# A change to a kernel

A Trainium2 kernel in raw Bass. Each change is traced through the code before it is run; then its result is given, and at the end why.

## The inputs

From the reference program:

~~~python
kernel_name = 'mk_prb_d1_jaxref_r8_658770'
_drawn_inputs = setup_inputs
def setup_inputs(seed: int=0):
    np.random.seed(seed)
    _w = jnp.asarray
    def _L0_attn_setup():
        import jax, jax.numpy as jnp
        import numpy as np
        import itertools
        B, T, C, H = (2, 256, 128, 8)
        HD = C // H
        def _head_dirs():
            signs = [-1.0, 1.0]
            tri = np.array(list(itertools.product(signs, repeat=3)), dtype=np.float32)
            tri = tri / np.linalg.norm(tri, axis=1, keepdims=True)
            return jnp.asarray(tri[:H])
        key = jax.random.key(seed)
        ks = jax.random.split(key, 5)
        w = lambda k, sh: jax.random.normal(k, sh, dtype=jnp.float32) * 0.02
        return {'x': jax.random.normal(ks[0], (B, T, C), dtype=jnp.float32), 'Wq': w(ks[1], (H * 3, C)), 'Wk': w(ks[2], (H * 3, C)), 'Wv': w(ks[3], (C, C)), 'Wo': w(ks[4], (C, C)), 'scale': jnp.asarray(1.0 / np.sqrt(3.0), dtype=jnp.float32)}
    _L0_attn_in = _L0_attn_setup()
    def _L0_ffn_setup():
        import jax, jax.numpy as jnp
        import numpy as np
        def _bitlinear(x, w_latent):
            scale = jax.lax.stop_gradient(jnp.clip(jnp.mean(jnp.abs(w_latent), axis=1, keepdims=True), 1e-05, None))
            tern = jnp.clip(jnp.round(w_latent / scale), -1.0, 1.0)
            w = w_latent + jax.lax.stop_gradient(tern - w_latent)
            return x @ (w * scale).T
        key = jax.random.key(seed)
        ks = jax.random.split(key, 6)
        dim, hidden, rank = (128, 512, 16)
        B, S = (4, 512)
        x = jax.random.normal(ks[0], (B, S, dim), dtype=jnp.float32)
        w_fc = 0.02 * jax.random.normal(ks[1], (hidden, dim), dtype=jnp.float32)
        w_proj = 0.02 * jax.random.normal(ks[2], (dim, hidden), dtype=jnp.float32)
        u = 0.02 * jax.random.normal(ks[3], (hidden, rank), dtype=jnp.float32)
        v = 0.02 * jax.random.normal(ks[4], (rank, dim), dtype=jnp.float32)
        fast_b = jax.random.normal(ks[5], (rank, rank), dtype=jnp.float32)
        gate = jnp.float32(0.05)
        return {'x': x, 'fast_b': fast_b, 'w_fc': w_fc, 'w_proj': w_proj, 'u': u, 'v': v, 'gate': gate}
    _L0_ffn_in = _L0_ffn_setup()
    _d = {'L0_attn_x': _L0_attn_in['x'], 'L0_attn_Wq': _L0_attn_in['Wq'], 'L0_attn_Wk': _L0_attn_in['Wk'], 'L0_attn_Wv': _L0_attn_in['Wv'], 'L0_attn_Wo': _L0_attn_in['Wo'], 'L0_attn_scale': _L0_attn_in['scale'], 'L0_ffn_fast_b': _L0_ffn_in['fast_b'], 'L0_ffn_w_fc': _L0_ffn_in['w_fc'], 'L0_ffn_w_proj': _L0_ffn_in['w_proj'], 'L0_ffn_u': _L0_ffn_in['u'], 'L0_ffn_v': _L0_ffn_in['v'], 'L0_ffn_gate': _L0_ffn_in['gate']}
    _x0 = _d['L0_attn_x']
    _d['L0_attn_x'] = jax.random.normal(jax.random.fold_in(jax.random.key(seed), 1), (2, 1024, 128), dtype=_x0.dtype)
    del _x0
    return _d
def setup_inputs(seed=0):
    import zlib
    import numpy as np
    out = dict(_drawn_inputs(seed))
    spreads = {}
    factors = {'L0_attn_Wq': 8.0,
     'L0_attn_Wk': 8.0,
     'L0_attn_Wv': 8.0,
     'L0_attn_Wo': 8.0,
     'L0_ffn_fast_b': 8.0,
     'L0_ffn_w_fc': 4.266,
     'L0_ffn_w_proj': 3.242,
     'L0_ffn_u': 8.0,
     'L0_ffn_v': 8.0}
    for name, (base, spread) in spreads.items():
        noise = np.random.default_rng([zlib.crc32(name.encode()), seed]).standard_normal(out[name].shape)
        drawn = base * np.exp(spread * noise) if base else spread * noise
        out[name] = jnp.asarray(drawn.astype(out[name].dtype))
    for name, factor in factors.items():
        out[name] = (out[name] * factor).astype(out[name].dtype)
    return out
~~~

## The kernel

This version passes the check below.

~~~python
import concourse.bass as bass
from concourse import mybir
from contextlib import ExitStack
import numpy as np
B, T, C, H = 2, 1024, 128, 8
HD = C // H
HID, RANK = 512, 16
P = 128
NT = B * T // P
TPB = T // P
HG = 4
G = H // HG
CH = 512
NCH = T // CH
TPC = CH // P
NC = B * G * NCH
HC = HID // P
FP = HC // 2
NPART = 3
NQ = 3 * H
MROW = 3 * NPART * NPART
NEG = -1.0e30
LN_EPS = 1e-05
MIN_SCALE = 1e-05
PSLOTS = 4
TICK, WARM = 3.41, 1.275
VB, AB = 3, 2
CID, CMASK, CSEL = 0, P, 2 * P
CDIR = CSEL + 8 * P
CONE = CDIR + NQ
CEND = CONE + 1
def constants():
    k = np.zeros((P, CEND), np.float32)
    k[:, CID:CID + P] = np.eye(P)
    k[:, CMASK:CMASK + P] = np.where(np.arange(P)[None, :] > np.arange(P)[:, None], NEG, 0.0)
    for g in range(G):
        for j in range(HG):
            for i in range(NPART):
                for n in range(NPART):
                    for d in range(3):
                        col = 32 * j + 3 * (NPART * i + n) + d
                        comp = 3 * (HG * g + j) + d
                        for side, part, row in ((0, i, comp), (1, n, NQ + comp)):
                            low = part == 2
                            at = CSEL + ((2 * side + low) * G + g) * P + col
                            k[row if low else row + 64 * part, at] = 1.0
    signs = np.array([[-1.0 if not (h >> (2 - d)) & 1 else 1.0 for d in range(3)] for h in range(H)], np.float32)
    dirs = signs / np.linalg.norm(signs, axis=1, keepdims=True)
    for h in range(H):
        k[3 * h:3 * h + 3, CDIR + 3 * h:CDIR + 3 * h + 3] = np.outer(dirs[h], dirs[h])
    for j in range(HG):
        k[32 * j + MROW:32 * j + MROW + NPART, CONE] = 1.0
    return k
def coords(c):
    return c // (G * NCH), c // NCH % G, c % NCH
def max_units(c):
    chunk = coords(c)[2]
    units = []
    for i in range(TPC * chunk, TPC * (chunk + 1)):
        for half in range(chunk + 1):
            keys = min(CH, P * (i + 1) - CH * half)
            heads = CH // keys
            units += [(i, half, h, heads, keys) for h in range(0, HG, heads)]
    return units
def steps(c):
    chunk = coords(c)[2]
    out = []
    for j in range(TPC * (chunk + 1)):
        first = max(0, P * (j - TPC * chunk))
        out.append((j, first, CH - first))
    return out
STEP0 = [sum(len(steps(k)) for k in range(c)) for c in range(NC + 1)]
LAST = B * NCH - 1
def quarter(b, chunk):
    return b * NCH + chunk
def spec(item):
    kind, c = item[0], item[1]
    behind = [(kind, c - 1)] if kind in ("var", "std", "xn", "xT", "qk", "mid", "low", "v") and c else []
    if kind == "x":
        return 0, None, "dma", 3.4 + 0.9 * c, []
    if kind in ("mix", "casts"):
        return 0, None, "dve", {"mix": 0.2, "casts": 1.1}[kind], [("x", 3)]
    if kind == "weights":
        return {"wqk": (0.4, "v", "dve", 0.15, [("mix", 0)]), "wvo": (0.3, "v", "dve", 0.4, []),
                "lora_u": (0.3, "v", "dve", 0.6, []), "lora_b": (0.9, "v", "dve", 0.6, [("weights", "lora_u")]),
                "w1": (1.8, "v", "dve", 0.6, [("weights", "lora_b"), ("ternary", 0)]),
                "w2": (0.3, "v", "dve", 0.6, [("ternary", 1)])}[c]
    if kind == "ternary":
        return 0, None, "pool", 5.0, [("signs", c)]
    if kind == "signs":
        return 0, None, "dve", 2.5, [("weights", "wvo")]
    if kind == "var":
        return 0, None, "dve", 1.6, [("x", c)] + behind
    if kind == "std":
        return 0, None, "act", 0.3, [("var", c)] + behind
    if kind == "xn":
        return 0, None, "dve", 2.1, [("std", c)] + behind
    if kind == "xT":
        return 0.22, "a", "act", 0.5, [("xn", c)] + behind
    if kind == "qk":
        return 0.86, "v", "dve", 1.2, [("xT", c), ("weights", "wqk")] + behind + \
            ([("mid", c - 2), ("low", c - 2)] if c >= 2 else [])
    if kind == "mid":
        return 0, None, "act", 0.5, [("qk", c)] + behind
    if kind == "low":
        return 0, None, "dve", 0.6, [("mid", c)] + behind
    if kind == "sel":
        return 0.86, "a", "act", 1.05, [("low", c), ("casts", 0)]
    if kind == "v":
        return 0.86, "a", "act", 0.5, [("xT", c), ("weights", "wvo")] + behind
    if kind == "load":
        b, g = c // G, c % G
        deps = [("sel", quarter(b, item[2]), g)]
        if c >= G:
            old = (c - G) * NCH + NCH - 1
            deps.append(("st", old, len(steps(old)) - 1, 1))
        return 0, None, "dma", 4.0, deps
    if kind == "ffn":
        return 1.72, "a", "act", 0.93, [("weights", "w1"), ("xT", c // FP)]
    if kind == "square":
        return 0, None, "pool", 2.4, [("ffn", c)]
    if kind == "y0":
        return 0.88, "a" if item[2] == 0 else None, None, 0, \
            [("weights", "w2")] + [("square", c * FP + j) for j in range(FP)]
    if kind == "y":
        if c == LAST:
            return 0.9, None, "dve", 0.65, [("oB", c)] + [("y0", c, n) for n in range(TPC)]
        return 4.5, "v", "dve", 0.65, [("oB", c), ("weights", "w2")] + [("square", c * FP + j) for j in range(FP)]
    if kind == "oB":
        return 0.22, "v", "dve", 0.6, [("oT", (c // NCH * G + G - 1) * NCH + c % NCH)]
    b, g, chunk = coords(c)
    if kind == "max":
        i, half, h, heads, keys = max_units(c)[item[2]]
        deps = [("load", b * G + g, chunk), ("casts", 0)] + ([("prep", c - 2)] if c >= 2 else [])
        return heads * (keys / 2400 + 0.003), "v", "dve", 0.075 * (heads if half == chunk else 1) + heads * keys / 960, deps
    if kind == "top":
        return 0, None, "dve", 0.15, [("max", c, len(max_units(c)) - 1)]
    if kind == "prep":
        return 0, None, "pool", 1.3, [("top", c)]
    if kind == "maxT":
        return 0.22, "v", "dve", 0.6, [("prep", c)]
    if kind == "st":
        step, pair = item[2:]
        n, cols = STEP0[c] + step, steps(c)[step][2]
        deps = [("maxT", c)] + [("load", b * G + g, k) for k in range(chunk + 1)]
        if n >= PSLOTS:
            deps.append(("pv",) + STEPS[n - PSLOTS])
        return 2 * (cols / 2400 + 0.003) + (0.11 if steps(c)[step][0] >= TPC * chunk else 0), "a", "act", \
            0.075 + 2 * cols / 1200, deps
    if kind == "pv":
        deps = [("st", c, item[2], 1)] + [("v", quarter(b, k)) for k in range(chunk + 1)]
        if item[2] == 0 and c >= 1:
            deps.append(("ocopy", c - 1))
        return 4 * steps(c)[item[2]][2] / 2400 + 0.06, None, None, 0, deps
    if kind == "ocopy":
        return 0, None, "act", 0.5, [("pv", c, len(steps(c)) - 1)]
    assert kind == "oT"
    return 0.22, "v", "dve", 0.8, [("ocopy", c)]
STEPS = [(c, n) for c in range(NC) for n in range(len(steps(c)))]
EXTRA = [0, 0.15, 0, 0, 0.1, 0.2, 1.0, 0, 0.45]
LEADS = {0: 0.25, 6: 0.5, 8: 0.6}
def schedule():
    maxima, values, tokens, feed = [], [], [], []
    for c in range(NC):
        units = [("max", c, u) for u in range(len(max_units(c)))]
        maxima += units[:3] + ([("maxT", c - 1)] if c else []) + units[3:] + [("top", c), ("prep", c)]
    maxima.append(("maxT", NC - 1))
    tail = []
    for c in range(NC):
        for n in range(len(steps(c))):
            values += [("st", c, n, 0), ("st", c, n, 1)]
            if n:
                values.append(("pv", c, n - 1))
            elif c:
                values += [("pv", c - 1, len(steps(c - 1)) - 1), ("ocopy", c - 1)]
            if n == 1:
                values += tail
                tail = []
            if n == 2 and c:
                values.append(("oT", c - 1))
                b, g, chunk = coords(c - 1)
                if g == G - 1:
                    tail = [("oB", quarter(b, chunk)), ("y", quarter(b, chunk))]
            if n == 3:
                values += tail
                tail = []
    c, q = NC - 1, LAST
    values += [("y0", q, 0), ("pv", c, len(steps(c)) - 1), ("ocopy", c), ("y0", q, 1), ("oT", c), ("y0", q, 2),
               ("oB", q), ("y0", q, 3), ("y", q)]
    def prologue(q):
        items = [("xT", q), ("qk", q), ("mid", q), ("low", q)]
        for g in range(G):
            items += [("sel", q, g)] + ([("load", g, q)] if q < NCH else [])
        return items + [("v", q)]
    quarters = B * NCH
    inputs = [("x", q) for q in range(quarters)] + [("mix", 0), ("weights", "wqk"), ("casts", 0), ("weights", "wvo")]
    norms = [item for q in range(quarters) for item in (("var", q), ("std", q))]
    early = [[("xn", q)] + prologue(q) for q in range(NCH)]
    tokens = [("xn", q) for q in range(NCH, quarters)] + [x for q in range(NCH, quarters) for x in prologue(q)]
    loads = [("load", k, chunk) for k in range(G, B * G) for chunk in range(NCH)]
    feed = [("signs", 0), ("ternary", 0), ("signs", 1), ("ternary", 1), ("weights", "lora_u"),
            ("weights", "lora_b"), ("weights", "w1"), ("weights", "w2")]
    for f in range(B * NCH * FP):
        feed += [("ffn", f), ("square", f)]
    order, done = [], {}
    tick = [0.0, 0.0, False]
    clock = {"pe": 0.0, "dve": 0.0, "act": 0.0, "pool": 0.0}
    banks = {"v": [0.0] * VB, "a": [0.0] * AB}
    count = {"v": 0, "a": 0}
    def start(item):
        pe, ring, reader, cost, deps = spec(item)
        if any(d not in done for d in deps):
            return None
        at = max([0.0] + [done[d] for d in deps])
        if pe:
            at = max(at, clock["pe"])
            if ring:
                at = max(at, banks[ring][count[ring] % len(banks[ring])])
        elif reader != "dma":
            at = max(at, clock[reader])
        return at
    def place(item):
        pe, ring, reader, cost, deps = spec(item)
        at = start(item)
        order.append(item)
        if pe:
            while at >= tick[0] + TICK:
                tick[:] = tick[0] + TICK, 0.0, tick[1] >= WARM
            clock["pe"] = at = at + (pe if tick[2] else 2 * pe)
            tick[1] += pe
            at += 0.2
        if reader and reader != "dma":
            at = clock[reader] = max(clock[reader], at) + cost
        elif reader:
            at += cost
        done[item] = at + 0.1
        if ring:
            banks[ring][count[ring] % len(banks[ring])] = at + 0.1
            count[ring] += 1
    streams = [maxima, values, inputs, early[0], early[1], norms, tokens, loads, feed]
    works = [sum(spec(x)[0] + spec(x)[3] for x in stream) for stream in streams]
    left = list(works)
    def late(n):
        ahead = left[1] / works[1] - left[n] / works[n]
        return EXTRA[n] + (20.0 if n in LEADS and ahead > LEADS[n] else 0.0)
    while any(streams):
        best = None
        for n, stream in enumerate(streams):
            if stream and (at := start(stream[0])) is not None:
                at += late(n)
                if best is None or at < best[0]:
                    best = (at, n)
        assert best is not None, [x[:1] for x in streams]
        item = streams[best[1]].pop(0)
        left[best[1]] -= spec(item)[0] + spec(item)[3]
        place(item)
    return order
ORDER = schedule()
VEC_UNITS = [x for x in ORDER if spec(x)[1] == "v"]
ACT_UNITS = [x for x in ORDER if spec(x)[1] == "a"]
VEC_AT = {x: n for n, x in enumerate(VEC_UNITS)}
ACT_AT = {x: n for n, x in enumerate(ACT_UNITS)}
def build(nc, x, Wq, Wk, Wv, Wo, scale, fast_b, w_fc, w_proj, u, v, gate, consts, out):
    f32, bf16 = mybir.dt.float32, mybir.dt.bfloat16
    ALU, ACT, AX = mybir.AluOpType, mybir.ActivationFunctionType, mybir.AxisListType
    ctx = ExitStack()
    with ctx:
        def sb(name, shape, dt=f32):
            return ctx.enter_context(nc.sbuf_tensor(name, shape, dt))
        def ps(name, shape):
            return ctx.enter_context(nc.psum_tensor(name, shape, f32))
        def sem(name):
            return ctx.enter_context(nc.semaphore(name))
        x_sb = sb("x_sb", [P, NT, C])
        xn = sb("xn", [P, NT, C])
        xnT = sb("xnT", [P, B * T])
        k_sb = sb("k_sb", [P, CEND])
        ident = k_sb[:, CID:CID + P]
        ident16 = sb("ident16", [P, P], bf16)
        mask16 = sb("mask16", [P, P], bf16)
        mask_row = sb("mask_row", [P, CH])
        sel16 = sb("sel16", [P, 8, P], bf16)
        Wq_sb, Wk_sb = sb("Wq_sb", [NQ, C]), sb("Wk_sb", [NQ, C])
        Wv_sb, Wo_sb = sb("Wv_sb", [P, C]), sb("Wo_sb", [P, C])
        scale_c, gate_c = sb("scale_c", [NQ, 1]), sb("gate_c", [RANK, 1])
        mix = sb("mix", [NQ, NQ])
        wqkT = sb("wqkT", [P, 2 * NQ])
        wvoT = sb("wvoT", [P, 2, P])
        wfc_sb, wpj_sb = sb("wfc_sb", [P, HC, C]), sb("wpj_sb", [P, HID])
        u_sb, v_sb = sb("u_sb", [P, HC, RANK]), sb("v_sb", [RANK, C])
        fb_sb = sb("fb_sb", [RANK, RANK])
        loraB, uT = sb("loraB", [RANK, HID]), sb("uT", [RANK, HID])
        fc_sc, pj_sc = sb("fc_sc", [P, 3, HC]), sb("pj_sc", [P, 3])
        w1T, w2T = sb("w1T", [P, HID]), sb("w2T", [P, HC, C])
        stats, mv = sb("stats", [P, NT, 6]), sb("mv", [P, NT, 2])
        var, std, rstd, nwt = sb("var", [P, NT]), sb("std", [P, NT]), sb("rstd", [P, NT]), sb("nwt", [P, NT])
        Pr = sb("Pr", [P, PSLOTS, HG, CH])
        res = sb("res", [2 * NQ, 2, CH])
        part_hm, part_lo = sb("part_hm", [P, B * T], bf16), sb("part_lo", [2 * NQ, B * T], bf16)
        Qr, Kr = sb("Qr", [P, G, B * T], bf16), sb("Kr", [P, G, B * T], bf16)
        Kz = sb("Kz", [P, G, HG, T], bf16)
        V = sb("V", [P, NT, H, 32])
        r2 = sb("r2", [P, HC, B * T])
        tern = sb("tern", [P, 2, 2, HC, C])
        pm = sb("pm", [P, 2, 2, TPC, HG])
        nmax, nres = sb("nmax", [P, 2, TPC, HG]), sb("nres", [P, TPC, HG])
        M16 = sb("M16", [P, 2, TPC, HG, 32], bf16)
        oT = sb("oT", [P, 2, CH])
        inv = sb("inv", [P, 2, TPC, HG])
        on = sb("on", [P, 2, TPC, G, HG, HD])
        onT = sb("onT", [P, 2, CH])
        y_sb = xn
        vbank = [ps(f"vbank{i}", [P, CH]) for i in range(VB)]
        abank = [ps(f"abank{i}", [P, 2, CH]) for i in range(AB)]
        obank = ps("obank", [P, CH])
        ld_x = [sem(f"ld_x{i}") for i in range(4)]
        ld_id, ld_k, ld_qk, ld_vo, ld_fc, ld_pj, ld_lora = (
            sem(n) for n in ("ld_id", "ld_k", "ld_qk", "ld_vo", "ld_fc", "ld_pj", "ld_lora"))
        v_full, v_free, a_full, a_free = (sem(n) for n in ("v_full", "v_free", "a_full", "a_free"))
        kz_ready = [[sem(f"kz_ready{g}{n}") for n in range(NCH)] for g in range(G)]
        o_copied = sem("o_copied")
        dve_chain, pool_chain = sem("dve_chain"), sem("pool_chain")
        mix_ready, casts_ready, heads_zero, parts_zero, ones_ready, m_zero = (
            sem(n) for n in ("mix_ready", "casts_ready", "heads_zero", "parts_zero", "ones_ready", "m_zero"))
        var_ready, std_ready, xn_ready = sem("var_ready"), sem("std_ready"), sem("xn_ready")
        hi_ready, mid_ready, lo_ready = sem("hi_ready"), sem("mid_ready"), sem("lo_ready")
        fc_signs, pj_signs, w1_ready, w2_ready = (sem(n) for n in ("fc_signs", "pj_signs", "w1_ready", "w2_ready"))
        r2_ready, maxima_ready, prep_ready, pv_done, stored = (
            sem(n) for n in ("r2_ready", "maxima_ready", "prep_ready", "pv_done", "stored"))
        last_full, last_summed = sem("last_full"), sem("last_summed")
        block = ctx.enter_context(nc.Block())
        @block.sync
        def _(sp):
            xv = x.rearrange("b (n p) c -> p (b n) c", p=P)
            ov = out.rearrange("b (n p) c -> p (b n) c", p=P)
            def load_tokens(q):
                sp.dma_start(x_sb[:, TPC * q:TPC * (q + 1), :], xv[:, TPC * q:TPC * (q + 1), :]).then_inc(ld_x[q], 16)
            load_tokens(0)
            load_tokens(1)
            sp.dma_start(k_sb[:, P:CEND], consts[:, P:CEND]).then_inc(ld_k, 16)
            load_tokens(2)
            load_tokens(3)
            sp.dma_start(Wv_sb[:, :], Wv).then_inc(ld_vo, 16)
            sp.dma_start(Wo_sb[:, :], Wo).then_inc(ld_vo, 16)
            sp.dma_start(wfc_sb[:, :, :], w_fc.rearrange("(j p) c -> p j c", p=P)).then_inc(ld_fc, 16)
            sp.dma_start(wpj_sb[:, :], w_proj).then_inc(ld_pj, 16)
            sp.dma_start(u_sb[:, :, :], u.rearrange("(j p) r -> p j r", p=P)).then_inc(ld_lora, 16)
            sp.dma_start(v_sb[:, :], v).then_inc(ld_lora, 16)
            sp.dma_start(fb_sb[:, :], fast_b).then_inc(ld_lora, 16)
            sp.dma_start(gate_c[:, :], gate.to_broadcast([RANK, 1])).then_inc(ld_lora, 16)
            sp.wait_ge(heads_zero, 1)
            for item in ORDER:
                if item[0] == "load":
                    _, k, chunk = item
                    b, g = k // G, k % G
                    sp.wait_ge(a_free, ACT_AT[("sel", quarter(b, chunk), g)] + 1)
                    if k >= G:
                        c = (k - G) * NCH + NCH - 1
                        sp.wait_ge(a_full, ACT_AT[("st", c, len(steps(c)) - 1, 1)] + 1)
                    for h in range(HG):
                        r = slice(32 * h, 32 * h + 32)
                        sp.dma_start(Kz[r, g, h, chunk * CH:(chunk + 1) * CH],
                                     Kr[r, g, b * T + chunk * CH:b * T + (chunk + 1) * CH]
                                     ).then_inc(kz_ready[g][chunk], 16)
                elif item[0] == "y":
                    if item[1] < LAST:
                        sp.wait_ge(v_free, VEC_AT[item] + 1)
                    else:
                        sp.wait_ge(last_summed, 1)
                    t0 = item[1] * TPC
                    sp.dma_start(ov[:, t0:t0 + TPC, :], y_sb[:, t0:t0 + TPC, :]).then_inc(stored, 16)
            sp.wait_ge(stored, 16 * B * NCH)
        @block.gpsimd
        def _(pool):
            chain = [0]
            def link(ins):
                chain[0] += 1
                ins.then_inc(pool_chain, 1)
                pool.wait_ge(pool_chain, chain[0])
            nc.gpsimd.memset(part_hm[:, :].bitcast(f32), 0.0).then_inc(parts_zero, 1)
            nc.gpsimd.memset(Kz[:, :, :, :].rearrange("p g h t -> p (g h t)").bitcast(f32), 0.0).then_inc(heads_zero, 1)
            nc.gpsimd.memset(V[:, :, :, HD:32], 1.0).then_inc(ones_ready, 1)
            nc.gpsimd.memset(M16[:, :, :, :, :].rearrange("p s n h r -> p (s n h r)").bitcast(f32), 0.0
                             ).then_inc(m_zero, 1)
            pool.wait_ge(m_zero, 1)
            wp = wpj_sb[:, :].rearrange("p (j c) -> p j c", j=HC)
            ternaries = ((wfc_sb[:, :, :], fc_sc[:, 0, :, None].to_broadcast([P, HC, C]), fc_signs, w1_ready),
                         (wp, pj_sc[:, 0:1, None].to_broadcast([P, HC, C]), pj_signs, w2_ready))
            for item in ORDER:
                if item[0] == "ternary":
                    w, sc, signs, ready = ternaries[item[1]]
                    pool.wait_ge(signs, 2)
                    above, below = tern[:, item[1], 0, :, :], tern[:, item[1], 1, :, :]
                    link(nc.gpsimd.tensor_tensor(above, above, below, ALU.subtract))
                    link(nc.gpsimd.tensor_tensor(below, above, w, ALU.subtract))
                    link(nc.gpsimd.tensor_tensor(below, below, w, ALU.add))
                    nc.gpsimd.tensor_tensor(w, below, sc, ALU.mult).then_inc(ready, 1)
                elif item[0] == "square":
                    f = item[1]
                    q, j = f // FP, 2 * (f % FP)
                    r = r2[:, j:j + 2, q * CH:(q + 1) * CH]
                    pool.wait_ge(a_free, ACT_AT[("ffn", f)] + 1)
                    nc.gpsimd.tensor_tensor(r, r, r, ALU.mult).then_inc(r2_ready, 1)
                elif item[0] == "prep":
                    c = item[1]
                    s = c % 2
                    pool.wait_ge(maxima_ready, c + 1)
                    if c >= 2:
                        pool.wait_ge(v_full, VEC_AT[("maxT", c - 2)] + 1)
                    neg = nmax[:, s, :, :]
                    m = [M16[:, s, :, :, MROW + k] for k in range(NPART)]
                    link(nc.gpsimd.tensor_copy(m[0], neg))
                    link(nc.gpsimd.tensor_tensor(nres[:, :, :], neg, m[0], ALU.subtract))
                    link(nc.gpsimd.tensor_copy(m[1], nres[:, :, :]))
                    nc.gpsimd.tensor_tensor(m[2], nres[:, :, :], m[1], ALU.subtract).then_inc(prep_ready, 1)
                    pool.wait_ge(prep_ready, c + 1)
        @block.vector
        def _(dve):
            chain = [0]
            def link(ins):
                chain[0] += 1
                ins.then_inc(dve_chain, 1)
                dve.wait_ge(dve_chain, chain[0])
            def filled(unit):
                dve.wait_ge(v_full, VEC_AT[unit] + 1)
                return vbank[VEC_AT[unit] % VB]
            link(nc.vector.memset(mask_row[:, :], 0.0))
            for item in ORDER:
                kind = item[0]
                if kind == "var":
                    q = item[1]
                    dve.wait_ge(ld_x[q], 16)
                    for n in range(TPC * q, TPC * (q + 1)):
                        last = nc.vector.bn_stats(stats[:, n, :], x_sb[:, n, :])
                    link(last)
                    for n in range(TPC * q, TPC * (q + 1)):
                        last = nc.vector.bn_aggr(mv[:, n, :], stats[:, n, :])
                    link(last)
                    s = slice(TPC * q, TPC * (q + 1))
                    nc.vector.tensor_scalar(var[:, s], mv[:, s, 1], LN_EPS, None, ALU.add).then_inc(var_ready, 1)
                elif kind == "mix":
                    dve.wait_ge(ld_qk, 48)
                    dve.wait_ge(ld_id, 16)
                    dve.wait_ge(ld_k, 16)
                    nc.vector.scalar_tensor_tensor(out=mix[:, :], in0=k_sb[0:NQ, CID:CID + NQ],
                                                   scalar=scale_c[:, 0:1], in1=k_sb[0:NQ, CDIR:CDIR + NQ],
                                                   op0=ALU.mult, op1=ALU.add).then_inc(mix_ready, 1)
                elif kind == "xn":
                    q = item[1]
                    s = slice(TPC * q, TPC * (q + 1))
                    dve.wait_ge(std_ready, q + 1)
                    link(nc.vector.reciprocal(rstd[:, s], std[:, s]))
                    link(nc.vector.tensor_tensor(nwt[:, s], rstd[:, s], rstd[:, s], ALU.mult))
                    link(nc.vector.tensor_tensor(nwt[:, s], nwt[:, s], var[:, s], ALU.mult))
                    link(nc.vector.tensor_scalar(nwt[:, s], nwt[:, s], -0.5, 1.5, ALU.mult, ALU.add))
                    link(nc.vector.tensor_tensor(rstd[:, s], rstd[:, s], nwt[:, s], ALU.mult))
                    for n in range(TPC * q, TPC * (q + 1)):
                        last = nc.vector.tensor_scalar(xn[:, n, :], x_sb[:, n, :], mv[:, n, 0:1], rstd[:, n:n + 1],
                                                       ALU.subtract, ALU.mult)
                    last.then_inc(xn_ready, 1)
                elif kind == "casts":
                    dve.wait_ge(ld_id, 16)
                    dve.wait_ge(ld_k, 16)
                    for dst, src in ((ident16[:, :], k_sb[:, CID:CID + P]), (mask16[:, :], k_sb[:, CMASK:CMASK + P]),
                                     (sel16[:, :, :], k_sb[:, CSEL:CDIR].rearrange("p (s c) -> p s c", c=P))):
                        nc.vector.tensor_copy(dst, src).then_inc(casts_ready, 1)
                    link(nc.vector.tensor_copy(mask_row[:, CH - P:CH], k_sb[:, CMASK:CMASK + P]))
                elif kind == "weights":
                    src = filled(item)
                    if item[1] == "wqk":
                        ins = nc.vector.tensor_copy(wqkT[:, :], src[:, 0:2 * NQ])
                    elif item[1] == "wvo":
                        ins = nc.vector.tensor_copy(wvoT[:, :, :], src[:, 0:2 * P].rearrange("p (k c) -> p k c", c=P))
                    elif item[1] == "lora_u":
                        ins = nc.vector.tensor_copy(uT[:, :], src[0:RANK, :])
                    elif item[1] == "lora_b":
                        ins = nc.vector.tensor_scalar(loraB[:, :], src[0:RANK, :], gate_c[:, 0:1], None, ALU.mult)
                    elif item[1] == "w1":
                        ins = nc.vector.tensor_copy(w1T[:, :], src[:, :])
                    else:
                        ins = nc.vector.tensor_copy(w2T[:, :, :], src[:, :].rearrange("p (j c) -> p j c", j=HC))
                    ins.then_inc(v_free, 1)
                elif kind == "qk":
                    q = item[1]
                    cols = slice(q * CH, (q + 1) * CH)
                    src = filled(item)
                    dve.wait_ge(hi_ready, q + 1)
                    if q >= 2:
                        dve.wait_ge(mid_ready, q - 1)
                        dve.wait_ge(lo_ready, q - 1)
                    nc.vector.tensor_tensor(res[:, q % 2, :], src[0:2 * NQ, :], part_hm[0:2 * NQ, cols],
                                            ALU.subtract).then_inc(v_free, 1)
                elif kind == "low":
                    q = item[1]
                    cols = slice(q * CH, (q + 1) * CH)
                    dve.wait_ge(mid_ready, q + 1)
                    nc.vector.tensor_tensor(part_lo[:, cols], res[:, q % 2, :], part_hm[64:64 + 2 * NQ, cols],
                                            ALU.subtract).then_inc(lo_ready, 1)
                elif kind == "signs":
                    if item[1] == 0:
                        dve.wait_ge(ld_fc, 16)
                        link(nc.vector.tensor_reduce(out=fc_sc[:, 1, :], in_=wfc_sb[:, :, :], op=ALU.add, axis=AX.X,
                                                     apply_absolute_value=True))
                        link(nc.vector.tensor_scalar(fc_sc[:, 0, :], fc_sc[:, 1, :], 1.0 / C, MIN_SCALE,
                                                     ALU.mult, ALU.max))
                        nc.vector.tensor_scalar(fc_sc[:, 1, :], fc_sc[:, 0, :], 0.5, None, ALU.mult)
                        link(nc.vector.tensor_scalar(fc_sc[:, 2, :], fc_sc[:, 0, :], -0.5, None, ALU.mult))
                        for k, op in enumerate((ALU.is_gt, ALU.is_lt)):
                            nc.vector.tensor_tensor(tern[:, 0, k, :, :], wfc_sb[:, :, :],
                                                    fc_sc[:, 1 + k, :, None].to_broadcast([P, HC, C]),
                                                    op).then_inc(fc_signs, 1)
                    else:
                        dve.wait_ge(ld_pj, 16)
                        link(nc.vector.tensor_reduce(out=pj_sc[:, 1:2], in_=wpj_sb[:, :], op=ALU.add, axis=AX.X,
                                                     apply_absolute_value=True))
                        link(nc.vector.tensor_scalar(pj_sc[:, 0:1], pj_sc[:, 1:2], 1.0 / HID, MIN_SCALE,
                                                     ALU.mult, ALU.max))
                        nc.vector.tensor_scalar(pj_sc[:, 1:2], pj_sc[:, 0:1], 0.5, None, ALU.mult)
                        link(nc.vector.tensor_scalar(pj_sc[:, 2:3], pj_sc[:, 0:1], -0.5, None, ALU.mult))
                        for k, op in enumerate((ALU.is_gt, ALU.is_lt)):
                            nc.vector.tensor_scalar(tern[:, 1, k, :, :].rearrange("p j c -> p (j c)"), wpj_sb[:, :],
                                                    pj_sc[:, 1 + k:2 + k], None, op).then_inc(pj_signs, 1)
                elif kind == "max":
                    c = item[1]
                    i, half, h0, heads, keys = max_units(c)[item[2]]
                    if item[2] == 0 and c >= 2:
                        dve.wait_ge(prep_ready, c - 1)
                    src = filled(item)
                    if half < coords(c)[2]:
                        last = nc.vector.tensor_reduce(out=pm[:, c % 2, half, i % TPC, h0:h0 + 1], in_=src[:, 0:keys],
                                                       op=ALU.max, axis=AX.X, negate=True)
                    else:
                        for n in range(heads):
                            s_n = src[:, n * keys:(n + 1) * keys]
                            last = nc.vector.tensor_tensor_reduce(
                                out=s_n, in0=s_n,
                                in1=mask_row[:, CH - keys:CH], scale=1.0, scalar=NEG, op0=ALU.add, op1=ALU.max,
                                accum_out=pm[:, c % 2, half, i % TPC, h0 + n:h0 + n + 1])
                    last.then_inc(v_free, 1)
                elif kind == "top":
                    c = item[1]
                    dve.wait_ge(v_free, VEC_AT[("max", c, len(max_units(c)) - 1)] + 1)
                    if coords(c)[2]:
                        ins = nc.vector.scalar_tensor_tensor(out=nmax[:, c % 2, :, :], in0=pm[:, c % 2, 1, :, :],
                                                             scalar=-1.0, in1=pm[:, c % 2, 0, :, :],
                                                             op0=ALU.mult, op1=ALU.min)
                    else:
                        ins = nc.vector.tensor_scalar(nmax[:, c % 2, :, :], pm[:, c % 2, 0, :, :], -1.0, None, ALU.mult)
                    ins.then_inc(maxima_ready, 1)
                elif kind == "maxT":
                    b, g, chunk = coords(item[1])
                    q = Qr[:, g, b * T + chunk * CH:b * T + (chunk + 1) * CH]
                    src = filled(item)
                    nc.vector.tensor_tensor(q, src[:, :], q, ALU.add).then_inc(v_free, 1)
                elif kind == "oT":
                    c = item[1]
                    b, g, chunk = coords(c)
                    o = filled(item)[:, :].rearrange("p (n h r) -> p n h r", n=TPC, h=HG)
                    link(nc.vector.reciprocal(inv[:, c % 2, :, :], o[:, :, :, HD]))
                    if b and g == 0:
                        dve.wait_ge(v_full, VEC_AT[("oB", quarter(b - 1, chunk))] + 1)
                    nc.vector.tensor_tensor(on[:, chunk, :, g, :, :], o[:, :, :, 0:HD],
                                            inv[:, c % 2, :, :, None].to_broadcast([P, TPC, HG, HD]),
                                            ALU.mult).then_inc(v_free, 1)
                elif kind == "oB":
                    src = filled(item)
                    nc.vector.tensor_copy(onT[:, item[1] % NCH, :], src[:, :]).then_inc(v_free, 1)
                elif kind == "y":
                    t0 = item[1] * TPC
                    if item[1] < LAST:
                        src, done = filled(item)[:, :], v_free
                    else:
                        dve.wait_ge(last_full, 1)
                        src, done = abank[ACT_AT[("y0", LAST, 0)] % AB][:, 0, :], last_summed
                    nc.vector.tensor_tensor(y_sb[:, t0:t0 + TPC, :], src.rearrange("p (n c) -> p n c", n=TPC),
                                            x_sb[:, t0:t0 + TPC, :], ALU.add).then_inc(done, 1)
        @block.scalar
        def _(act):
            def filled(unit):
                act.wait_ge(a_full, ACT_AT[unit] + 1)
                return abank[ACT_AT[unit] % AB]
            act.dma_start(k_sb[:, CID:CID + P], consts[:, CID:CID + P]).then_inc(ld_id, 16)
            act.dma_start(scale_c[:, :], scale.to_broadcast([NQ, 1])).then_inc(ld_qk, 16)
            act.dma_start(Wq_sb[:, :], Wq).then_inc(ld_qk, 16)
            act.dma_start(Wk_sb[:, :], Wk).then_inc(ld_qk, 16)
            for item in ORDER:
                kind = item[0]
                if kind == "std":
                    s = slice(TPC * item[1], TPC * (item[1] + 1))
                    act.wait_ge(var_ready, item[1] + 1)
                    nc.scalar.activation(std[:, s], var[:, s], ACT.Sqrt).then_inc(std_ready, 1)
                elif kind == "xT":
                    src = filled(item)
                    nc.scalar.copy(xnT[:, item[1] * CH:(item[1] + 1) * CH], src[:, 0, :]).then_inc(a_free, 1)
                elif kind == "qk":
                    q = item[1]
                    act.wait_ge(v_full, VEC_AT[item] + 1)
                    if q == 0:
                        act.wait_ge(parts_zero, 1)
                    nc.scalar.copy(part_hm[0:2 * NQ, q * CH:(q + 1) * CH],
                                   vbank[VEC_AT[item] % VB][0:2 * NQ, :]).then_inc(hi_ready, 1)
                elif kind == "mid":
                    q = item[1]
                    cols = slice(q * CH, (q + 1) * CH)
                    act.wait_ge(v_free, VEC_AT[("qk", q)] + 1)
                    nc.scalar.copy(part_hm[64:64 + 2 * NQ, cols], res[:, q % 2, :]).then_inc(mid_ready, 1)
                elif kind == "sel":
                    _, q, g = item
                    cols = slice(q * CH, (q + 1) * CH)
                    src = filled(item)
                    nc.scalar.copy(Qr[:, g, cols], src[:, 0, :])
                    nc.scalar.activation(Kr[:, g, cols], src[:, 1, :], ACT.Identity,
                                         bias=k_sb[:, CONE:CONE + 1]).then_inc(a_free, 1)
                elif kind == "v":
                    q = item[1]
                    src = filled(item)
                    if q == 0:
                        act.wait_ge(ones_ready, 1)
                    nc.scalar.copy(V[:, q * TPC:(q + 1) * TPC, :, 0:HD],
                                   src[:, 0, :].rearrange("p (n h d) -> p n h d", h=H, d=HD)).then_inc(a_free, 1)
                elif kind == "ffn":
                    q, j = item[1] // FP, 2 * (item[1] % FP)
                    src = filled(item)
                    nc.scalar.activation(r2[:, j:j + 2, q * CH:(q + 1) * CH], src[:, :, :],
                                         ACT.Relu).then_inc(a_free, 1)
                elif kind == "st":
                    _, c, step, pair = item
                    n = STEP0[c] + step
                    cols = steps(c)[step][2]
                    if n >= PSLOTS and pair == 0:
                        act.wait_ge(pv_done, n - PSLOTS + 1)
                    src = filled(item)
                    nc.scalar.activation(Pr[:, n % PSLOTS, 2 * pair:2 * pair + 2, 0:cols], src[:, :, 0:cols],
                                         ACT.Exp).then_inc(a_free, 1)
                elif kind == "ocopy":
                    c = item[1]
                    act.wait_ge(pv_done, STEP0[c + 1])
                    if c >= 2:
                        act.wait_ge(v_full, VEC_AT[("oT", c - 2)] + 1)
                    nc.scalar.copy(oT[:, c % 2, :], obank[:, :]).then_inc(o_copied, 1)
        @block.tensor
        def _(pe):
            def empty(unit):
                if unit in VEC_AT:
                    n = VEC_AT[unit]
                    if n >= VB:
                        pe.wait_ge(v_free, n - VB + 1)
                    return vbank[n % VB]
                n = ACT_AT[unit]
                if n >= AB:
                    pe.wait_ge(a_free, n - AB + 1)
                return abank[n % AB]
            def vec_read(unit):
                pe.wait_ge(v_free, VEC_AT[unit] + 1)
            def act_read(unit):
                pe.wait_ge(a_free, ACT_AT[unit] + 1)
            def hidden_part(o, q, n):
                t = (q * TPC + n) * P
                for j in range(HC):
                    nc.tensor.matmul(o[:, n * P:(n + 1) * P], r2[:, j, t:t + P], w2T[:, j, :],
                                     start=j == 0 and (n == 0 or q < LAST), stop=False)
            for item in ORDER:
                kind = item[0]
                if kind == "weights":
                    o = empty(item)
                    if item[1] == "wqk":
                        pe.wait_ge(ld_id, 16)
                        pe.wait_ge(ld_qk, 48)
                        pe.wait_ge(mix_ready, 1)
                        nc.tensor.matmul(o[:, 0:NQ], Wq_sb[:, :], mix[:, :], start=True, stop=True)
                        last = nc.tensor.matmul(o[:, NQ:2 * NQ], Wk_sb[:, :], k_sb[0:NQ, CID:CID + NQ],
                                                start=True, stop=True)
                    elif item[1] == "wvo":
                        pe.wait_ge(ld_vo, 32)
                        nc.tensor.transpose(o[:, 0:P], Wv_sb[:, :], ident)
                        last = nc.tensor.transpose(o[:, P:2 * P], Wo_sb[:, :], ident)
                    elif item[1] == "lora_u":
                        pe.wait_ge(ld_lora, 64)
                        for j in range(HC):
                            last = nc.tensor.transpose(o[0:RANK, j * P:(j + 1) * P], u_sb[:, j, :], ident)
                    elif item[1] == "lora_b":
                        vec_read(("weights", "lora_u"))
                        last = nc.tensor.matmul(o[0:RANK, :], fb_sb[:, :], uT[:, :], start=True, stop=True)
                    elif item[1] == "w1":
                        pe.wait_ge(w1_ready, 1)
                        vec_read(("weights", "lora_b"))
                        for j in range(HC):
                            nc.tensor.matmul(o[:, j * P:(j + 1) * P], wfc_sb[:, j, :], ident, start=True, stop=False)
                            last = nc.tensor.matmul(o[:, j * P:(j + 1) * P], v_sb[:, :], loraB[:, j * P:(j + 1) * P],
                                                    start=False, stop=True)
                    else:
                        pe.wait_ge(w2_ready, 1)
                        for j in range(HC):
                            last = nc.tensor.transpose(o[:, j * P:(j + 1) * P], wpj_sb[:, j * P:(j + 1) * P], ident)
                    last.then_inc(v_full, 1)
                elif kind == "xT":
                    q = item[1]
                    o = empty(item)
                    pe.wait_ge(xn_ready, q + 1)
                    if q == 0:
                        pe.wait_ge(ld_id, 16)
                    for n in range(TPC):
                        last = nc.tensor.transpose(o[:, 0, n * P:(n + 1) * P], xn[:, q * TPC + n, :], ident)
                    last.then_inc(a_full, 1)
                elif kind == "qk":
                    q = item[1]
                    o = empty(item)
                    act_read(("xT", q))
                    vec_read(("weights", "wqk"))
                    nc.tensor.matmul(o[0:2 * NQ, :], wqkT[:, :], xnT[:, q * CH:(q + 1) * CH], start=True,
                                     stop=True).then_inc(v_full, 1)
                elif kind == "sel":
                    _, q, g = item
                    cols = slice(q * CH, (q + 1) * CH)
                    o = empty(item)
                    pe.wait_ge(casts_ready, 3)
                    pe.wait_ge(mid_ready, q + 1)
                    pe.wait_ge(lo_ready, q + 1)
                    for side in range(2):
                        nc.tensor.matmul(o[:, side, :], sel16[:, 2 * side * G + g, :], part_hm[:, cols],
                                         start=True, stop=False)
                        last = nc.tensor.matmul(o[:, side, :], sel16[0:2 * NQ, (2 * side + 1) * G + g, :],
                                                part_lo[:, cols], start=False, stop=True)
                    last.then_inc(a_full, 1)
                elif kind == "v":
                    q = item[1]
                    o = empty(item)
                    act_read(("xT", q))
                    vec_read(("weights", "wvo"))
                    for n in range(TPC):
                        t = slice((q * TPC + n) * P, (q * TPC + n + 1) * P)
                        last = nc.tensor.matmul(o[:, 0, n * P:(n + 1) * P], xnT[:, t], wvoT[:, 0, :],
                                                start=True, stop=True)
                    last.then_inc(a_full, 1)
                elif kind == "ffn":
                    q, j = item[1] // FP, 2 * (item[1] % FP)
                    o = empty(item)
                    vec_read(("weights", "w1"))
                    act_read(("xT", q))
                    for k in range(2):
                        last = nc.tensor.matmul(o[:, k, :], w1T[:, (j + k) * P:(j + k + 1) * P],
                                                xnT[:, q * CH:(q + 1) * CH], start=True, stop=True)
                    last.then_inc(a_full, 1)
                elif kind == "max":
                    c = item[1]
                    b, g, chunk = coords(c)
                    i, half, h0, heads, keys = max_units(c)[item[2]]
                    if item[2] == 0:
                        act_read(("sel", quarter(b, chunk), g))
                        pe.wait_ge(kz_ready[g][chunk], 16 * HG * (b + 1))
                    o = empty(item)
                    q0 = b * T + i * P
                    for n in range(heads):
                        last = nc.tensor.matmul(o[:, n * keys:(n + 1) * keys],
                                                Qr[:, g, q0:q0 + P], Kz[:, g, h0 + n, half * CH:half * CH + keys],
                                                start=True, stop=True)
                    last.then_inc(v_full, 1)
                elif kind == "maxT":
                    c = item[1]
                    o = empty(item)
                    pe.wait_ge(prep_ready, c + 1)
                    for n in range(TPC):
                        last = nc.tensor.matmul(o[:, n * P:(n + 1) * P],
                                                M16[:, c % 2, n, :, :].rearrange("p j r -> p (j r)"), ident16[:, :],
                                                start=True, stop=True)
                    last.then_inc(v_full, 1)
                elif kind == "st":
                    _, c, step, pair = item
                    b, g, chunk = coords(c)
                    j, first, cols = steps(c)[step]
                    o = empty(item)
                    if step == 0 and pair == 0:
                        vec_read(("maxT", c))
                    q0 = b * T + chunk * CH + first
                    for n in range(2):
                        diag = j >= TPC * chunk
                        last = nc.tensor.matmul(o[:, n, 0:cols], Kz[:, g, 2 * pair + n, j * P:(j + 1) * P],
                                                Qr[:, g, q0:q0 + cols], start=True, stop=not diag)
                        if diag:
                            last = nc.tensor.matmul(o[:, n, 0:P], mask16[:, :], ident16[:, :],
                                                    start=False, stop=True)
                    last.then_inc(a_full, 1)
                elif kind == "pv":
                    _, c, step = item
                    b, g, chunk = coords(c)
                    j, first, cols = steps(c)[step]
                    n = STEP0[c] + step
                    if step == 0:
                        act_read(("v", quarter(b, chunk)))
                        if c:
                            pe.wait_ge(o_copied, c)
                    act_read(("st", c, step, 1))
                    for h in range(HG):
                        last = nc.tensor.matmul(obank[32 * h:32 * h + 32, first:CH],
                                                V[:, b * TPB + j, HG * g + h, :], Pr[:, n % PSLOTS, h, 0:cols],
                                                start=step == 0, stop=step == len(steps(c)) - 1)
                    last.then_inc(pv_done, 1)
                elif kind == "oT":
                    c = item[1]
                    o = empty(item)
                    pe.wait_ge(o_copied, c + 1)
                    for n in range(TPC):
                        last = nc.tensor.transpose(o[:, n * P:(n + 1) * P], oT[:, c % 2, n * P:(n + 1) * P], ident)
                    last.then_inc(v_full, 1)
                elif kind == "oB":
                    b, chunk = item[1] // NCH, item[1] % NCH
                    o = empty(item)
                    vec_read(("oT", (b * G + G - 1) * NCH + chunk))
                    for n in range(TPC):
                        last = nc.tensor.transpose(o[:, n * P:(n + 1) * P],
                                                   on[:, chunk, n, :, :, :].rearrange("p g h d -> p (g h d)"), ident)
                    last.then_inc(v_full, 1)
                elif kind == "y0":
                    _, q, n = item
                    if n == 0:
                        last_bank = empty(item)[:, 0, :]
                        vec_read(("weights", "w2"))
                        pe.wait_ge(r2_ready, (q + 1) * FP)
                    hidden_part(last_bank, q, n)
                elif kind == "y":
                    q = item[1]
                    o = last_bank if q == LAST else empty(item)
                    vec_read(("oB", q))
                    vec_read(("weights", "w2"))
                    pe.wait_ge(r2_ready, (q + 1) * FP)
                    for n in range(TPC):
                        if q < LAST:
                            hidden_part(o, q, n)
                        last = nc.tensor.matmul(o[:, n * P:(n + 1) * P], onT[:, q % NCH, n * P:(n + 1) * P],
                                                wvoT[:, 1, :], start=False, stop=q < LAST or n == TPC - 1)
                    last.then_inc(last_full if q == LAST else v_full, 1)
_INS = ["L0_attn_x", "L0_attn_Wq", "L0_attn_Wk", "L0_attn_Wv", "L0_attn_Wo", "L0_attn_scale", "L0_ffn_fast_b",
        "L0_ffn_w_fc", "L0_ffn_w_proj", "L0_ffn_u", "L0_ffn_v", "L0_ffn_gate"]
def kernel(**inputs):
    import numpy as _np
    import concourse.bacc as _bacc
    from concourse import mybir as _mybir
    from concourse.bass_utils import run_bass_kernel_spmd as _run
    nc = _bacc.Bacc("TRN2", target_bir_lowering=False, num_devices=1)
    arrays, args = {}, []
    for name in _INS:
        a = _np.ascontiguousarray(inputs[name])
        if a.ndim == 0:
            a = a.reshape(1, 1)
        arrays[f"in_{name}"] = a
        args.append(nc.dram_tensor(f"in_{name}", a.shape, _mybir.dt.from_np(a.dtype), kind="ExternalInput").ap())
    k = constants()
    arrays["in_consts"] = k
    args.append(nc.dram_tensor("in_consts", k.shape, _mybir.dt.float32, kind="ExternalInput").ap())
    args.append(nc.dram_tensor("out_y", (B, T, C), _mybir.dt.float32, kind="ExternalOutput").ap())
    build(nc, *args)
    r = _run(nc, [arrays], core_ids=[0])
    return r.results[0]["out_y"]
~~~

## The check

Each version is built for the chip and then run in the instruction-level simulator with its race detector on. The run must end, and the outputs must be finite and agree with the reference within bounds. A version can fail by a data race, a semaphore race, a deadlock, NaN or inf, wrong values, a read of memory that it has not written, or a refusal by the build. The simulator fills memory that was never written with NaN and refuses most reads of bytes that still belong to an earlier tile.

## Change 1, to the kernel above

~~~diff
--- before.py
+++ after.py
@@ -157,8 +157,8 @@
     assert kind == "oT"
     return 0.22, "v", "dve", 0.8, [("ocopy", c)]
 STEPS = [(c, n) for c in range(NC) for n in range(len(steps(c)))]
-EXTRA = [0, 0.15, 0, 0, 0.1, 0.2, 1.0, 0, 0.45]
-LEADS = {0: 0.25, 6: 0.5, 8: 0.6}
+EXTRA = [0.35, 0.45, -0.65, -0.65, 0.35, 0.45, 0.15, 0.4, 0.55]
+LEADS = {0: 0.25, 6: 0.88, 8: 0.98}
 def schedule():
     maxima, values, tokens, feed = [], [], [], []
     for c in range(NC):
@@ -496,6 +496,7 @@
                     dve.wait_ge(mid_ready, q + 1)
                     nc.vector.tensor_tensor(part_lo[:, cols], res[:, q % 2, :], part_hm[64:64 + 2 * NQ, cols],
                                             ALU.subtract).then_inc(lo_ready, 1)
+                    dve.wait_ge(lo_ready, q + 1)
                 elif kind == "signs":
                     if item[1] == 0:
                         dve.wait_ge(ld_fc, 16)
~~~

### Trace

1. Hunks.
- Hunk 1: `EXTRA` and `LEADS` take new values. They enter only `late(n)`, so they alter the interleaving in `ORDER`, hence `VEC_AT`, `ACT_AT`, the `vbank`/`abank` assignment and the values waited on `v_full`, `v_free`, `a_full`, `a_free`.
- Hunk 2: `dve.wait_ge(lo_ready, q + 1)` follows the `low` instruction on VectorE; touches `lo_ready`, `part_lo`, `res`, `part_hm`.

2. Hunk 2: can the wait stall? The line before is `.then_inc(lo_ready, 1)`. `low` has `behind = [(kind, c - 1)]`, so q = 0..3 give 1, 2, 3, 4 with one incrementer. The wait is met by VectorE's own instruction. It only adds order.

3. Can the new `ORDER` deadlock? `start` returns `None` until every dependency is in `done`, and all engines walk the same `ORDER`. Each wait must name an earlier item. `empty` waits `v_free >= n - VB + 1`, the reader of an earlier unit. `mid_ready`/`lo_ready >= q - 1` match deps `("mid", c - 2), ("low", c - 2)`. `lo_ready >= q + 1` in `sel` matches `("low", c)`. The `maxT c-2` wait in `prep c` is stream order of `maxima`. The `oT c-2`, `oB` and `pv_done` waits are stream order of `values`. Every wait points backwards.

4. Counting semaphores: does the count still mean the same item? `r2_ready` follows `feed` order. `xn_ready` is incremented from three streams, but `("xn", c - 1)` is a dependency. `hi_ready`, `mid_ready`, `var_ready`, `std_ready` likewise. `kz_ready[g][chunk]` receives batch 1 only after `a_full` passes the last `st` of chunk `(k - G) * NCH + 1`, which follows the batch 0 wait of 64. Independent of priorities.

5. Waits implied by position. `wvo` on TensorE has no deps and waits only `ld_vo`, yet reads `ident`. In `inputs` it stands after `("weights", "wqk")`, which waits `ld_id`. `lora_u` follows `signs 0`, which depends on `wvo`. Stream order is fixed, so this closes. `gate_c` is covered through `ld_lora >= 64` and `v_full`. `mask_row` is written under `link`, and `max` depends on `casts`.

6. `low q` followed by `qk q+1` on VectorE. `low q` reads `res[:, q % 2]`, `part_hm[64:112, cols q]` and writes `part_lo[:, cols q]`. `qk q+1` reads `part_hm[0:48, cols q+1]` and writes `res[:, (q+1) % 2]`: disjoint. For q = 2, `qk` rewrites `res[:, 0]` after `mid_ready >= 1`, `lo_ready >= 1`; for q = 3, slot 1 after 2 and 2. `low q` reads `res` through the chain `v_free` → `mid` → `mid_ready`.

7. Hang condition. `low` has two SBUF inputs, `res` starting at partition 0 and `part_hm` at 64. The Trainium skill, "VectorE: DVE Perf Modes", states that such an instruction can hang with a later Vector instruction when no wait on it, no explicit drain and no held instruction comes after it, up to and including the later one, and their second reads share a quadrant. A new neighbour after `low`, for example `signs` or `xn`, could be exposed. The added `wait_ge(lo_ready, q + 1)` is a wait on that instruction directly after it, so no later one is exposed. The operands themselves are unchanged.

8. `qk` bank read by two engines. ScalarE copies after `v_full`; VectorE reads after `hi_ready >= q + 1`, then frees. Serial in any order.

9. `y0` holds `abank[ACT_AT[("y0", LAST, 0)] % AB]` and never increments `a_full` or `a_free`. Is it still the last "a" unit? It depends on `square 6`, `square 7`, thus all `ffn`; it follows every `st` in `values`; the final `st` and `pv` need all `sel`, `xT`. `v 3` is needed by `("pv", 7, 0)`, earlier in `values`. It remains last.

10. `y_sb = xn`: `y q` writes `xn` tiles read by `xT q` on TensorE. `y` depends on squares of `ffn`, which waited `act_read(("xT", q))`; the chain `r2_ready` → `v_full` orders the write.

11. Same-engine pairs on VectorE that new neighbours could expose. `pm[:, c % 2]` rewritten by `max c` after `prep_ready >= c - 1`; `nmax` rewritten by `top c` after those `max` units. `inv[:, c % 2]` in `oT c`: read by `oT c-2`; `link` in `oT c-1` waits on a later VectorE instruction. `signs` uses `link` and order within the item is unchanged. `var` and `xn` share `mv` through `var_ready` → `std_ready`. `onT[:, q % NCH]` in `oB q+2`: its bank fill on TensorE follows `y q` in `values`.

12. `Kz` reload against `max` reads: the `a_full` wait is on a matmul after `maxT`, which follows all `max` units of that chunk on TensorE. Batch 0 loads wait `heads_zero`. `max c` with chunk 1 waits only `kz_ready[g][1]`, while chunk 0 was waited in `max c-1`, earlier in `maxima`.

13. No shape or allocation changes; arithmetic is identical. The exact new `ORDER` is not run by hand, but every dependency traced rests on deps, stream order or a semaphore. The riskiest point is the new VectorE neighbour after `low`, closed by `dve.wait_ge(lo_ready, q + 1)`. The forecast is a pass.

Verdict before the run: it passes the check (chance of passing: 88 in 100).

### Result

The version passed the check.

## Why change 1 passed

A near version failed with a data race:

~~~text
RaceCondition: Serialization hazard (Vector (DVE) instruction with SBUF inputs in different quadrants then Vector (DVE) read through the second SBUF read interface): the earlier instruction is DVE instruction #186 and engine DVE is only synchronized with DVE instructions through #185 when the current instruction issues; the earlier instruction's two SBUF tensor inputs start in different quadrants (groups of 32 partitions), the current one has two SBUF tensor inputs or may run in a two-port perf mode (trn2: and reads a quadrant of the earlier one's second input), and the engine does not wait until it is empty before any instruction after the earlier one, the current one included: it can hang. [cut]
~~~

From that version to this one:

~~~diff
--- before.py
+++ after.py
@@ -497,4 +497,5 @@
                     nc.vector.tensor_tensor(part_lo[:, cols], res[:, q % 2, :], part_hm[64:64 + 2 * NQ, cols],
                                             ALU.subtract).then_inc(lo_ready, 1)
+                    dve.wait_ge(lo_ready, q + 1)
                 elif kind == "signs":
                     if item[1] == 0:
~~~

The new `EXTRA` and `LEADS` only reorder `ORDER`, which gives `low` new neighbours on VectorE. `low` is the one VectorE instruction whose two SBUF inputs start in different quadrants: `res[:, q % 2, :]` at partition 0 and `part_hm[64:64 + 2 * NQ, cols]` at partitions 64 to 111.

The deciding rule is in the Trainium skill, "VectorE: DVE Perf Modes", which gives it as a model. Such an instruction can hang with a later one that reads a shared quadrant through the second SBUF read interface, unless a wait on the earlier instruction, an explicit drain or a held instruction lies between them or the later one is itself held. The message states the same rule.

`dve.wait_ge(lo_ready, q + 1)` waits on `low` itself, whatever follows it. The near version lacks this line and failed: the engine is "only synchronized with DVE instructions through #185", so not with #186. The message, as printed, ties neither instruction to a line of the kernel. #186 must be a `low`. The later one is likely `top`, which reads `pm` from SBUF on 128 partitions after a `v_free` wait that a `max` placed before `low` can already have met.

The original kernel had no such wait. It was likely protected by its order, with a covering wait such as `lo_ready >= q - 1` in `qk` or a `link` coming first. That order is not printed. Behaviour on the chip: not run.

The trace in hindsight. Step 7 decided it: it named the quadrant hazard on `low` and the added wait that closes it, and the near version's failure, beside this version's pass, confirms both. 

Step 7's examples "`signs` or `xn`" were a guess. Both open with a single-input instruction under `link` (`tensor_reduce`, `reciprocal`) for which no two-port mode is listed, so `top` is the likelier partner. Step 7 also did not ask what protected `low` in the original order.

Step 13 left the new `ORDER` uncomputed. The pass settles, for the simulator and this order, that the waits in steps 3 to 5 and 9 to 12 hold. It settles nothing about the chip.

To carry over. When schedule priorities change in a raw Bass kernel that has a VectorE instruction with two SBUF inputs starting in different quadrants, check that a wait on that instruction or an explicit drain follows it, or a held instruction (the later one included), before any later VectorE instruction with two SBUF inputs or a two-port mode that reads a quadrant of its second input. An earlier order may have supplied that protection only by position.
